# Softmax log-sum step rebuilt without the Ln activation: bit-pattern guess, Exp correction and a short series, one half on GpSimd and one on VectorE

A Trainium2 kernel in raw Bass, reviewed for correctness before it was run.

## The reference

~~~python
import numpy as np
import jax
import jax.numpy as jnp
def _softmax(x, axis=-1):
    return jax.nn.softmax(x, axis=axis)
def _gelu(x):
    return jax.nn.gelu(x, approximate=True)
def _silu(x):
    return jax.nn.silu(x)
def _sigmoid(x):
    return jax.nn.sigmoid(x)
def _layernorm(x, axis=-1, eps=1e-05):
    m = jnp.mean(x, axis=axis, keepdims=True)
    v = jnp.var(x, axis=axis, keepdims=True)
    return (x - m) / jnp.sqrt(v + eps)
def _scatter_add(tgt, idx, src, axis=0):
    return tgt.at[idx].add(src)
def _segment_sum(src, seg, n):
    return jax.ops.segment_sum(src, seg, n)
kernel_name = 'mk_sandwich_d1_jaxref_r4_3dfba7'
def setup_inputs(seed: int=0):
    np.random.seed(seed)
    _w = jnp.asarray
    def _L0_attn_setup():
        import jax, jax.numpy as jnp
        import numpy as np
        import math
        EMBED_DIM = 512
        NUM_HEADS = 16
        HEAD_DIM = EMBED_DIM // NUM_HEADS
        SCALE = 1.0 / math.sqrt(HEAD_DIM)
        _BASE = 2.0 ** (-2.0 ** (-(math.log2(NUM_HEADS) - 3)))
        ALIBI_SLOPES = np.array([_BASE ** i for i in range(1, NUM_HEADS + 1)], dtype=np.float32)
        key = jax.random.key(seed)
        ks = jax.random.split(key, 7)
        B, L, D, R_KV, R_Q = (2, 512, EMBED_DIM, 128, 384)
        std = 0.02
        return {'hidden_states': jax.random.normal(ks[0], (B, L, D), jnp.float32), 'Wq_down': jax.random.normal(ks[1], (R_Q, D), jnp.float32) * std, 'Wq_up': jax.random.normal(ks[2], (NUM_HEADS * HEAD_DIM, R_Q), jnp.float32) * std, 'Wkv_down': jax.random.normal(ks[3], (R_KV, D), jnp.float32) * std, 'k_up': jax.random.normal(ks[4], (NUM_HEADS, R_KV, HEAD_DIM), jnp.float32) * std, 'v_up': jax.random.normal(ks[5], (NUM_HEADS, R_KV, HEAD_DIM), jnp.float32) * std, 'Wo': jax.random.normal(ks[6], (D, D), jnp.float32) * std}
    _L0_attn_in = _L0_attn_setup()
    def _L0_ffn_setup():
        import jax, jax.numpy as jnp
        import numpy as np
        _FP4_LUT = jnp.array([0.0, 0.5, 1.0, 1.5, 2.0, 3.0, 4.0, 6.0, -0.0, -0.5, -1.0, -1.5, -2.0, -3.0, -4.0, -6.0], dtype=jnp.float32)
        GROUP_SIZE = 128
        EPS = 1e-06
        def _dequant_fp4(packed_i32, scales_f16, group_size):
            out_f, in_p = packed_i32.shape
            w = packed_i32.astype(jnp.uint32)
            shifts = jnp.arange(8, dtype=jnp.uint32) * 4
            nib = w[:, :, None] >> shifts & jnp.uint32(15)
            vals = _FP4_LUT[nib.astype(jnp.int32)].reshape(out_f, in_p * 8)
            s = scales_f16.astype(jnp.float32).T
            s_full = jnp.repeat(s, group_size, axis=1)
            return vals * s_full
        key = jax.random.key(seed)
        k1, k2, k3, k4, k5 = jax.random.split(key, 5)
        B, S, H, I = (4, 512, 512, 1408)
        x = jax.random.normal(k1, (B, S, H), dtype=jnp.float32)
        gate_up_packed = jax.random.randint(k2, (2 * I, H // 8), 0, 2147483647, dtype=jnp.int32)
        gate_up_scales = jax.random.uniform(k3, (H // GROUP_SIZE, 2 * I), dtype=jnp.float32).astype(jnp.float16)
        down_packed = jax.random.randint(k4, (H, I // 8), 0, 2147483647, dtype=jnp.int32)
        down_scales = jax.random.uniform(k5, (I // GROUP_SIZE, H), dtype=jnp.float32).astype(jnp.float16)
        return {'x': x, 'gate_up_packed': gate_up_packed, 'gate_up_scales': gate_up_scales, 'down_packed': down_packed, 'down_scales': down_scales}
    _L0_ffn_in = _L0_ffn_setup()
    _d = {'L0_attn_hidden_states': _L0_attn_in['hidden_states'], 'L0_attn_Wq_down': _L0_attn_in['Wq_down'], 'L0_attn_Wq_up': _L0_attn_in['Wq_up'], 'L0_attn_Wkv_down': _L0_attn_in['Wkv_down'], 'L0_attn_k_up': _L0_attn_in['k_up'], 'L0_attn_v_up': _L0_attn_in['v_up'], 'L0_attn_Wo': _L0_attn_in['Wo'], 'L0_ffn_gate_up_packed': _L0_ffn_in['gate_up_packed'], 'L0_ffn_gate_up_scales': _L0_ffn_in['gate_up_scales'], 'L0_ffn_down_packed': _L0_ffn_in['down_packed'], 'L0_ffn_down_scales': _L0_ffn_in['down_scales']}
    _x0 = _d['L0_attn_hidden_states']
    _d['L0_attn_hidden_states'] = jax.random.normal(jax.random.fold_in(jax.random.key(seed), 1), (16, 512, 512), dtype=_x0.dtype)
    del _x0
    return _d
def reference(L0_attn_hidden_states, L0_attn_Wq_down, L0_attn_Wq_up, L0_attn_Wkv_down, L0_attn_k_up, L0_attn_v_up, L0_attn_Wo, L0_ffn_gate_up_packed, L0_ffn_gate_up_scales, L0_ffn_down_packed, L0_ffn_down_scales):
    def _L0_attn_ref(hidden_states, Wq_down, Wq_up, Wkv_down, k_up, v_up, Wo):
        import jax, jax.numpy as jnp
        import numpy as np
        import math
        EMBED_DIM = 512
        NUM_HEADS = 16
        HEAD_DIM = EMBED_DIM // NUM_HEADS
        SCALE = 1.0 / math.sqrt(HEAD_DIM)
        _BASE = 2.0 ** (-2.0 ** (-(math.log2(NUM_HEADS) - 3)))
        ALIBI_SLOPES = np.array([_BASE ** i for i in range(1, NUM_HEADS + 1)], dtype=np.float32)
        B, L, D = hidden_states.shape
        q = hidden_states @ Wq_down.T @ Wq_up.T
        q = q.reshape(B, L, NUM_HEADS, HEAD_DIM).transpose(0, 2, 1, 3)
        c = hidden_states @ Wkv_down.T
        k = jnp.einsum('bsr,hrd->bhsd', c, k_up)
        v = jnp.einsum('bsr,hrd->bhsd', c, v_up)
        scores = jnp.einsum('bhqd,bhkd->bhqk', q, k) * SCALE
        pos = jnp.arange(L)
        dist = jnp.abs(pos[:, None] - pos[None, :]).astype(jnp.float32)
        slopes = jnp.asarray(ALIBI_SLOPES)
        scores = scores - slopes[None, :, None, None] * dist[None, None, :, :]
        causal = pos[:, None] >= pos[None, :]
        scores = jnp.where(causal[None, None], scores, -jnp.inf)
        attn = jax.nn.softmax(scores.astype(jnp.float32), axis=-1).astype(scores.dtype)
        out = jnp.einsum('bhqk,bhkd->bhqd', attn, v)
        out = out.transpose(0, 2, 1, 3).reshape(B, L, D)
        return out @ Wo.T
    def _L0_ffn_ref(x, gate_up_packed, gate_up_scales, down_packed, down_scales):
        import jax, jax.numpy as jnp
        import numpy as np
        _FP4_LUT = jnp.array([0.0, 0.5, 1.0, 1.5, 2.0, 3.0, 4.0, 6.0, -0.0, -0.5, -1.0, -1.5, -2.0, -3.0, -4.0, -6.0], dtype=jnp.float32)
        GROUP_SIZE = 128
        EPS = 1e-06
        def _dequant_fp4(packed_i32, scales_f16, group_size):
            out_f, in_p = packed_i32.shape
            w = packed_i32.astype(jnp.uint32)
            shifts = jnp.arange(8, dtype=jnp.uint32) * 4
            nib = w[:, :, None] >> shifts & jnp.uint32(15)
            vals = _FP4_LUT[nib.astype(jnp.int32)].reshape(out_f, in_p * 8)
            s = scales_f16.astype(jnp.float32).T
            s_full = jnp.repeat(s, group_size, axis=1)
            return vals * s_full
        I = gate_up_packed.shape[0] // 2
        w_gu = _dequant_fp4(gate_up_packed, gate_up_scales, GROUP_SIZE)
        w_down = _dequant_fp4(down_packed, down_scales, GROUP_SIZE)
        gate_up = jnp.einsum('bsh,oh->bso', x, w_gu)
        gate, up = (gate_up[..., :I], gate_up[..., I:])
        h = jax.nn.silu(gate) * up
        y = jnp.einsum('bsi,hi->bsh', h, w_down)
        rms = jnp.sqrt(jnp.mean(y * y, axis=-1, keepdims=True) + EPS)
        return y / rms
    x = L0_attn_hidden_states
    x = x + _layernorm(_L0_attn_ref(_layernorm(x, axis=-1), L0_attn_Wq_down, L0_attn_Wq_up, L0_attn_Wkv_down, L0_attn_k_up, L0_attn_v_up, L0_attn_Wo), axis=-1)
    x = x + _layernorm(_L0_ffn_ref(_layernorm(x, axis=-1), L0_ffn_gate_up_packed, L0_ffn_gate_up_scales, L0_ffn_down_packed, L0_ffn_down_scales), axis=-1)
    return x
_drawn_inputs = setup_inputs
def setup_inputs(seed=0):
    import zlib
    import numpy as np
    out = dict(_drawn_inputs(seed))
    spreads = {}
    factors = {'L0_attn_Wq_down': 4.225, 'L0_attn_Wq_up': 4.171, 'L0_attn_k_up': 4.197}
    for name, (base, spread) in spreads.items():
        noise = np.random.default_rng([zlib.crc32(name.encode()), seed]).standard_normal(out[name].shape)
        drawn = base * np.exp(spread * noise) if base else spread * noise
        out[name] = jnp.asarray(drawn.astype(out[name].dtype))
    for name, factor in factors.items():
        out[name] = (out[name] * factor).astype(out[name].dtype)
    return out
~~~

## The kernel before

This version passed the check below.

Parts that the change does not touch are left out, as marked.

~~~python
from contextlib import ExitStack
import concourse.bass as bass
import numpy as np
from concourse import mybir
B, L, D = 16, 512, 512
H, HD = 16, 32
RQ, RKV = 384, 128
I = 1408
P = 128
NT = L // P
KC = D // P
HG = P // HD
NG = H // HG
MI = I // P
GROUPS = D // P
UNITS = 2 * MI + MI
S_X, S_W, S_WQ, S_W4 = 2.0 ** 4, 2.0 ** 8, 2.0 ** 6, 2.0 ** 6
S_C, S_QK, S_V, S_H = 2.0 ** 4, 2.0 ** 4, 2.0 ** 6, 2.0 ** -8
S_SCORE = S_QK * S_QK
ROW_MAX = 1024.0
FP8_SCALE = 2.0 ** 6
EPS, RMS_EPS = 1e-5, 1e-6
COUNTS = {
    "dense": (0, 13, 43, 43), "freev": (0, 9, 31, 31), "freea": (0, 4, 12, 12), "spare": (0, 4, 8, 8),
    "sparefree": (0, 4, 8, 8), "hi": (0, 13, 17, 17),
    "mx": (0, 64, 64, 64), "low": (0, 64, 64, 64), "rowsum": (0, 64, 64, 64), "ln": (0, 2, 2, 2), "mh": (0, 2, 2, 2),
    "mt": (0, 2, 2, 2), "mrowc": (0, 2, 2, 2), "mrow": (0, 96, 96, 96),
    "st": (0, 64, 64, 64), "exp": (0, 64, 64, 64), "keep": (0, 16, 16, 16), "pv": (0, 16, 16, 16),
    "oh": (0, 4, 4, 4), "ol": (0, 4, 4, 4), "kst0": (0, 48, 48, 48), "kst1": (0, 48, 48, 48), "kst2": (0, 48, 48, 48), "kst3": (0, 48, 48, 48), "qstk0": (0, 192, 192, 192), "qstk1": (0, 192, 192, 192), "xin": (16, 16, 16, 0),
    "xres": (64, 0, 64, 64), "ln1": (4, 4, 4, 0), "ve": (1, 1, 7, 6), "rs": (1, 1, 7, 6),
    "add2": (0, 0, 4, 4), "ln3": (0, 0, 4, 4), "yn": (0, 0, 4, 4),
    "po": (0, 0, 4, 4), "out0": (16, 0, 32, 32), "out1": (16, 0, 32, 32), "tanh": (0, 0, 11, 11), "hh": (0, 0, 11, 11),
    "hl": (0, 0, 11, 11), "chain": (8, 20, 57, 49),
}
ATT_JOBS = {"C": 0, "Q": 1, "K": 3, "Q1": 7, "V": 9}
BOTH_JOBS = {"WO": 0, "C": 4, "Q": 5, "K": 7, "Q1": 11, "V": 13, "F": 17, "D": 17 + 2 * MI}
FFN_JOBS = {"WO": 0, "F": 4, "D": 4 + 2 * MI}
TAKES = {"WO": "a", "C": "v", "Q": "v", "K": "v", "Q1": "v", "V": "a", "F": "v", "D": "a"}
HALF = H * NT // 2
AHEAD = 46
SLOTS = ([((2 * s, 2 * s + 1), ()) for s in range(AHEAD // 2)] +
         [((AHEAD + s,), (s,)) for s in range(H * NT - AHEAD)] +
         [((), (H * NT - AHEAD + 2 * s, H * NT - AHEAD + 2 * s + 1)) for s in range(AHEAD // 2)])
NS = len(SLOTS)
LN_SPLIT, LN_ROWS, LN_COPY = (18, 42), (19, 43), (20, 44)
LN1_SLOT = 44
BEHIND = 4
THREE = 18
X_STAGES = 2
STEEP = 2
V_FIRST = 2
FIRST_UNITS = 4
UNIT_SLOT = [-1] * FIRST_UNITS + [2 * k for k in range(UNITS - FIRST_UNITS)]
DOWN_SLOT = 15
RING = 3
ACT_UNITS = [u for u in range(UNITS) if u < FIRST_UNITS or u % 2]
GU_PRODUCTS = 3 * KC
D_PRODUCTS = 3 * MI
D_FIRST = 18
F_FIRST = 24
D_TAIL = 12
PER_SLOT = [8] * (AHEAD // 2) + [5] * (H * NT - AHEAD) + [3.5] * (AHEAD // 2)
LN_AT = (16, 40)
PER_SLOT[17], PER_SLOT[18], PER_SLOT[41] = 11, 10, 11
UP_PRODUCTS = 2 * MI * GU_PRODUCTS
ALL_PRODUCTS = UP_PRODUCTS + NT * D_PRODUCTS
def cut(slot):
    todo = ALL_PRODUCTS - D_TAIL - F_FIRST
    return F_FIRST + int(todo * sum(PER_SLOT[:slot]) / sum(PER_SLOT) + 0.5)
def units_of(slot):
    return [u for u in range(UNITS) if UNIT_SLOT[u] == slot]
def act_units(u):
    return sum(1 for n in ACT_UNITS if n <= u)
def done(products):
    return next((s for s in range(NS) if cut(s + 1) >= products), NS) if products > F_FIRST else -2
# ... lines 76 to 79 left out
def layer_program(nc, x, wq_down, wq_up_t, wkv_down_t, k_up_t, v_up_t, wo_t, gu_packed, gu_scales,
# ... lines 81 to 83 left out
    ACT, ALU = mybir.ActivationFunctionType, mybir.AluOpType
    ctx = ExitStack()
    with ctx:
        def sb(name, shape, dt):
            return ctx.enter_context(nc.sbuf_tensor(name, shape, dt))
# ... lines 89 to 96 left out
        GUW, DNW = 2 * MI * (D // 8), KC * (I // 8)
        W, NSC = GUW + DNW, 2 * MI * GROUPS + KC * MI
# ... lines 99 to 127 left out
        AUG = 6
# ... lines 129 to 134 left out
        raw_wkv = raw[:, 8 * D:9 * D].rearrange("p (a b) -> p a b", a=KC)
        raw_wo = raw[:, 9 * D:13 * D].rearrange("p (a b) -> p a b", a=KC)
        mmax = sb("mmax", [P, L], bf16)
        tri_sb = sb("tri_sb", [P, P], f16)
        oc = sb("oc", [P, L], f32)
        id32 = sb("id32", [P, P], f32)
        id16 = sb("id16", [P, P], f16)
        idbig = sb("idbig", [P, P], f16)
        ncol = sb("ncol", [P, H * NT], f32)
        scol = sb("scol", [P, H * NT], f32)
        lcol = sb("lcol", [P, H * NT], f32)
        mh = sb("mh", [P, 2, 3 * HALF], f16)
        mrow = sb("mrow", [3 * HALF, 2, P], f16)
        half = sb("half", [P, NT], f32)
        st6 = {n: sb("st6_" + n, [P, NT, 6], f32) for n in ("ln1", "ln2", "ln3", "lo")}
        mv = {n: sb("mv_" + n, [P, NT, 2], f32) for n in ("ln1", "ln2", "ln3", "lo")}
        ve = {n: sb("ve_" + n, [P, NT], f32) for n in ("ln1", "ln2", "ln3", "lo")}
        rs = {n: sb("rs_" + n, [P, NT], f32) for n in ("ln1", "ln2", "ln3", "lo")}
        def ps(name):
            return ctx.enter_context(nc.psum_tensor(name, [P, 512], f32))
        dense = [ps(f"dense{i}") for i in range(3)]
        low_bank = [ps(f"low{i}") for i in range(2)]
        score = [ps(f"score{i}") for i in range(2)]
        psO = ps("psO")
        spare = low_bank + score
# ... lines 160 to 167 left out
        sem = {n: ctx.enter_context(nc.semaphore("s_" + n)) for n in COUNTS}
        s_wq = ctx.enter_context(nc.semaphore("s_wq"))
        s_w = ctx.enter_context(nc.semaphore("s_w"))
        s_wo = ctx.enter_context(nc.semaphore("s_wo"))
        s_gu = ctx.enter_context(nc.semaphore("s_gu"))
        s_dn = ctx.enter_context(nc.semaphore("s_dn"))
        s_dn_sc = ctx.enter_context(nc.semaphore("s_dn_sc"))
        s_dbits = ctx.enter_context(nc.semaphore("s_dbits"))
        s_wo_lo = ctx.enter_context(nc.semaphore("s_wo_lo"))
        s_id = ctx.enter_context(nc.semaphore("s_id"))
        s_zero_q = ctx.enter_context(nc.semaphore("s_zero_q"))
        s_zero_k = ctx.enter_context(nc.semaphore("s_zero_k"))
        s_const = ctx.enter_context(nc.semaphore("s_const"))
        s_aug = ctx.enter_context(nc.semaphore("s_aug"))
        s_passed_v = ctx.enter_context(nc.semaphore("s_passed_v"))
        s_passed_t = ctx.enter_context(nc.semaphore("s_passed_t"))
        s_mask = ctx.enter_context(nc.semaphore("s_mask"))
        s_half = ctx.enter_context(nc.semaphore("s_half"))
        s_bits = ctx.enter_context(nc.semaphore("s_bits"))
        s_prep_mm = ctx.enter_context(nc.semaphore("s_prep_mm"))
        s_prep_hi = ctx.enter_context(nc.semaphore("s_prep_hi"))
        s_prep_lo = ctx.enter_context(nc.semaphore("s_prep_lo"))
        s_raw_hi = ctx.enter_context(nc.semaphore("s_raw_hi"))
        s_raw_lo = ctx.enter_context(nc.semaphore("s_raw_lo"))
        s_blk = ctx.enter_context(nc.semaphore("s_blk"))
        s_own_hi = ctx.enter_context(nc.semaphore("s_own_hi"))
# ... lines 194 to 251 left out
        def _(pe):
# ... lines 253 to 288 left out
            def step(t, att, ffn, nxt):
# ... lines 290 to 387 left out
                def lse_rows(part):
                    dst = (psO, low_bank[0])[part]
                    pe.wait_ge(sem["mh"], val("mh", t, part + 1))
                    nc.tensor.transpose(dst[0:3 * HALF, 0:P // 2].bitcast(f16), mh[:, part, :],
                                        id16[:, :]).then_inc(sem["mt"], 1)
                def maximum(k):
# ... lines 394 to 398 left out
                    if k >= AHEAD:
                        pe.wait_ge(sem["rowsum"], val("rowsum", t, k - 1))
                    elif k >= 4:
                        pe.wait_ge(sem["rowsum"], val("rowsum", t, k - 3))
                    nc.tensor.matmul(mx_bank(k)[:, 0:P * (i + 1)], qst[0:P - 3, h, P * i:P * i + P],
                                     kst[0:P - 3, h, 0:P * (i + 1)], start=True, stop=True).then_inc(sem["mx"], 1)
                def transposed(e):
# ... lines 406 to 410 left out
                    if e == THREE + 2:
                        pe.wait_ge(sem["rowsum"], val("rowsum", t, H * NT))
                    elif e >= 2:
                        pe.wait_ge(sem["exp"], val("exp", t, e - 1 if e < THREE + 2 else e - 2))
                    ins = nc.tensor.matmul(st_bank(e)[:, 0:wide], kst[:, h, P * kt:P * kt + P],
                                     qst[:, h, P * kt:L], start=True, stop=h >= STEEP)
                    if h < STEEP:
                        ins = nc.tensor.matmul(st_bank(e)[:, 0:P], idbig[:, :], tri_sb[:, :], start=False, stop=True)
                    ins.then_inc(sem["st"], 1)
                def values(s):
                    g, kt = s // NT, s % NT
# ... lines 422 to 425 left out
                    for a in range(HG):
                        ins = nc.tensor.matmul(psO[HD * a:HD * a + HD, P * kt:L],
                                               v[:, kt, HD * (HG * g + a):HD * (HG * g + a) + HD],
                                               prob_of(s)[:, a, 0:wide], start=kt == 0, stop=kt == NT - 1)
                    ins.then_inc(sem["pv"], 1)
                if not att:
                    for m in range(MI):
# ... lines 433 to 472 left out
        def _(act):
            def prepare():
                act.wait_ge(s_w, 48)
                for dst, src in ((wkv[:, 0, :, :], raw_wkv), (kup[:, 0, :], raw_kup), (vup[:, 0, :], raw_vup)):
                    nc.scalar.activation(dst, src, ACT.Copy, scale=S_W).then_inc(s_raw_hi, 1)
                for c in range(KC):
                    act.wait_ge(s_prep_mm, c + 1)
                    nc.scalar.activation(wq[:, 0, c, :], wide_dense[c][:, :], ACT.Copy, scale=S_WQ).then_inc(s_prep_hi, 1)
            def unit(u):
                if u in ACT_UNITS:
                    act.wait_ge(s_prep_mm, KC + u + 1)
                    nc.scalar.activation(unit_dst(u, 0), dense[u % RING][:, :].rearrange("p (a b) -> p a b", a=4),
                                         ACT.Copy).then_inc(s_prep_hi, 1)
            def step(t, att, ffn, nxt):
                j = jobs(t)
                n_spare = [0]
                def high(n, dst, scale):
                    act.wait_ge(sem["dense"], val("dense", t, n + 1))
                    nc.scalar.activation(dst, bank(t, n)[:, :], ACT.Copy, scale=scale).then_inc(sem["hi"], 1)
                def high_spare(c, dst, scale):
                    n_spare[0] += 1
                    act.wait_ge(sem["spare"], val("spare", t, n_spare[0]))
                    nc.scalar.activation(dst, spare[c][:, :], ACT.Copy, scale=scale).then_inc(sem["hi"], 1)
                def tanh(m):
                    if m >= 2:
                        act.wait_ge(sem["hl"], val("hl", t, m - 1))
                    n = job_f(t, m, 0)
                    act.wait_ge(sem["dense"], val("dense", t, n + 1))
                    nc.scalar.activation(tb[:, m % 2, :], bank(t, n)[:, :], ACT.Tanh,
                                         scale=0.5 / (S_X * S_W4)).then_inc(sem["tanh"], 1)
                def o_copy(g):
                    act.wait_ge(sem["pv"], val("pv", t, NT * g + NT))
                    if g or not (isinstance(t, int) and t == 0):
                        act.wait_ge(sem["ol"], val("ol", t, g))
                    nc.scalar.activation(oc[:, :], psO[:, :], ACT.Copy).then_inc(sem["oh"], 1)
                def row_sum(k):
                    wide = P * (k % NT + 1)
                    act.wait_ge(sem["low"], val("low", t, k + 1))
                    nc.scalar.activation(mx_bank(k)[:, 0:wide], mx_bank(k)[:, 0:wide], ACT.Exp, scale=-1.0,
                                         bias=ncol[:, k:k + 1], accum_out=scol[:, k:k + 1]).then_inc(sem["rowsum"], 1)
                def log_sums(part):
                    act.wait_ge(sem["rowsum"], val("rowsum", t, HALF * (part + 1)))
                    nc.scalar.activation(lcol[:, HALF * part:HALF * part + HALF], scol[:, HALF * part:HALF * part + HALF],
                                         ACT.Ln).then_inc(sem["ln"], 1)
                def row_copy(part):
                    act.wait_ge(sem["mt"], val("mt", t, part + 1))
                    nc.scalar.activation(mrow[:, part, :], (psO, low_bank[0])[part][0:3 * HALF, 0:P // 2].bitcast(f16), ACT.Copy
                                         ).then_inc(sem["mrowc"], 1)
                def y_copy(i):
                    n = j["D"] + i
                    act.wait_ge(sem["dense"], val("dense", t, n + 1))
                    act.wait_ge(sem[f"out{i % 2}"], val(f"out{i % 2}", t, 16 * (i // 2)))
                    nc.scalar.activation(stage[:, i % 2, :], bank(t, n)[:, :], ACT.Copy).then_inc(sem["freea"], 1)
                if att:
                    for c in range(KC):
                        high_spare(c, xt[:, 0, c, :], S_X)
                if isinstance(t, int) and t == 0:
                    act.wait_ge(s_wo, 16)
                    nc.scalar.activation(wo[:, 0, :, :], raw_wo, ACT.Copy, scale=S_W).then_inc(s_raw_hi, 1)
                if ffn:
                    for i in range(NT):
                        n = j["WO"] + i
                        act.wait_ge(sem["dense"], val("dense", t, n + 1))
                        nc.scalar.activation(z[:, i, :], bank(t, n)[:, :], ACT.Copy).then_inc(sem["freea"], 1)
                if att:
# ... lines 538 to 548 left out
                    if ffn:
                        act.wait_ge(sem["add2"], val("add2", t, 4))
                    def v_copy(i):
                        n = j["V"] + i
                        act.wait_ge(sem["dense"], val("dense", t, n + 1))
                        nc.scalar.activation(v[:, i, :], bank(t, n)[:, :], ACT.Copy,
                                             scale=S_V / (S_C * S_W)).then_inc(sem["freea"], 1)
                    for i in range(V_FIRST):
                        v_copy(i)
# ... lines 558 to 569 left out
                if isinstance(t, int) and t == 0:
                    act.wait_ge(s_wo_lo, 1)
                    for u in units_of(-1):
                        unit(u)
                if ffn:
                    tanh(0)
                for slot, (low_tiles, exp_tiles) in enumerate(SLOTS):
                    for e in exp_tiles:
                        wide = L - P * (e // HG % NT)
                        act.wait_ge(sem["st"], val("st", t, e + 1))
                        nc.scalar.activation(prob_of(e // HG)[:, e % HG, 0:wide], st_bank(e)[:, 0:wide], ACT.Exp,
                                             scale=1.0 / S_SCORE).then_inc(sem["exp"], 1)
                    for k in low_tiles:
                        row_sum(k)
# ... lines 584 to 586 left out
                    for part in range(2):
                        if slot == LN_COPY[part]:
                            row_copy(part)
                    for e in exp_tiles:
                        if e % (HG * NT) == HG + 1 and e > HG * NT:
                            o_copy(e // (HG * NT) - 1)
                    if ffn:
                        for m in range(MI):
                            if m and slot == max(0, up_done(m, 0) + 1):
                                tanh(m)
                    for part in range(2):
                        if slot == LN_AT[part]:
                            log_sums(part)
                    if ffn:
                        for i in range(NT):
                            if slot == down_done(i) + 1:
                                y_copy(i)
                if ffn:
                    for i in range(NT):
                        if down_done(i) + 1 >= NS:
                            y_copy(i)
                o_copy(NG - 1)
            prepare()
            step(0, True, False, True)
            for t in range(1, B):
# ... lines 612 to 614 left out
        def _(dve):
            chain = [0]
            def link(t, ins):
                chain[0] += 1
                ins.then_inc(sem["chain"], 1)
            def apart():
                dve.sem_inc(s_passed_v, 1)
            def linked(t):
                dve.wait_ge(sem["chain"], chain[0] if t is None else val("chain", t, chain[0]))
            def moments(t, name, src, tiles, ready=None):
                for i in tiles:
                    if ready:
# ... lines 627 to 638 left out
            def prepare():
# ... lines 640 to 642 left out
                moments(None, "ln1", lambda i: xin[:, i, :], range(NT))
                nc.vector.tensor_scalar(ve["ln1"][:, :], mv["ln1"][:, :, 1], EPS, None, ALU.add).then_inc(sem["ve"], 1)
                dve.wait_ge(sem["rs"], 1)
                for i in range(NT):
                    normalise("ln1", xin[:, i, :], xin[:, i, :], i).then_inc(sem["ln1"], 1)
                for n, (dst, src, hi) in enumerate(((wkv[:, 1, :, :], raw_wkv, wkv[:, 0, :, :]),
                                                    (kup[:, 1, :], raw_kup, kup[:, 0, :]),
                                                    (vup[:, 1, :], raw_vup, vup[:, 0, :]))):
                    dve.wait_ge(s_raw_hi, n + 1)
                    nc.vector.scalar_tensor_tensor(dst, src, S_W, hi, ALU.mult, ALU.subtract).then_inc(s_raw_lo, 1)
                for c in range(KC):
                    dve.wait_ge(s_prep_hi, c + 1)
                    nc.vector.scalar_tensor_tensor(wq[:, 1, c, :], wide_dense[c][:, :], S_WQ, wq[:, 0, c, :],
                                                   ALU.mult, ALU.subtract).then_inc(s_prep_lo, 1)
            def decode(piece):
                ts = nc.vector.tensor_scalar
# ... lines 659 to 665 left out
                elif piece == 1:
                    dve.wait_ge(s_bits, 3)
                    ts(low3, words, 0x70707070, 2, ALU.bitwise_and, ALU.logical_shift_right).then_inc(s_bits, 1)
                    ts(sign, words, -0x7F7F7F80, None, ALU.bitwise_and).then_inc(s_bits, 1)
                else:
                    dve.wait_ge(s_bits, 5)
                    nc.vector.tensor_tensor(codes[:, 1, 0:GUW], low3, sign, ALU.bitwise_or).then_inc(s_bits, 1)
                    ts(sc32[:, 0:2 * MI * GROUPS], sc16[:, 0:2 * MI * GROUPS], FP8_SCALE * S_W4, None,
                       ALU.mult).then_inc(s_bits, 1)
            def decode_down():
                ts = nc.vector.tensor_scalar
# ... lines 677 to 684 left out
                ts(low3, words, 0x70707070, 2, ALU.bitwise_and, ALU.logical_shift_right).then_inc(s_dbits, 1)
                ts(sign, words, -0x7F7F7F80, None, ALU.bitwise_and).then_inc(s_dbits, 1)
                dve.wait_ge(s_dbits, 5)
                nc.vector.tensor_tensor(codes[:, 1, GUW:W], low3, sign, ALU.bitwise_or).then_inc(s_dbits, 1)
                dve.wait_ge(s_dn_sc, 16)
                ts(sc32[:, 2 * MI * GROUPS:NSC], sc16[:, 2 * MI * GROUPS:NSC], FP8_SCALE * S_W4, None,
                   ALU.mult).then_inc(s_dbits, 1)
            def unit(u):
                bank_ = dense[u % RING][:, :].rearrange("p (a b) -> p a b", a=4)
                if u in ACT_UNITS:
                    dve.wait_ge(s_prep_hi, KC + act_units(u))
                else:
                    dve.wait_ge(s_prep_mm, KC + u + 1)
                    nc.vector.tensor_scalar(unit_dst(u, 0), bank_, 1.0, None, ALU.mult).then_inc(s_own_hi, 1)
                    dve.wait_ge(s_own_hi, u + 1 - act_units(u))
                nc.vector.scalar_tensor_tensor(unit_dst(u, 1), bank_, 1.0, unit_dst(u, 0),
                                               ALU.mult, ALU.subtract).then_inc(s_prep_lo, 1)
            def step(t, att, ffn, nxt):
                j = jobs(t)
# ... lines 704 to 706 left out
                his = {"P1": 0, "C": 4, "Q": 5, "K": 7, "Q1": 11, "X2": 13 if att else 0}
                def low(kind, i, dst, scale, hi):
                    if kind in ("P1", "X2"):
                        n_spare[0] += 1
# ... lines 711 to 716 left out
                    dve.wait_ge(sem["hi"], val("hi", t, his[kind] + i + 1))
                    nc.vector.scalar_tensor_tensor(dst, src[:, :], scale, hi, ALU.mult, ALU.subtract).then_inc(done, 1)
                def ask_rstd(name):
                    n_ve[0] += 1
                    scale = {"ln1": 1.0, "ln2": (S_V * S_W) ** 2, "ln3": 1.0}[name]
                    nc.vector.tensor_scalar(ve[name][:, :], mv[name][:, :, 1], EPS * scale, None,
                                            ALU.add).then_inc(sem["ve"], 1)
                def gate(m):
                    n = job_f(t, m, 0)
                    dve.wait_ge(sem["tanh"], val("tanh", t, m + 1))
                    nc.vector.scalar_tensor_tensor(tb[:, m % 2, :], tb[:, m % 2, :], 1.0, bank(t, n)[:, :],
                                                   ALU.add, ALU.mult).then_inc(sem["freev"], 1)
                def up(m):
                    n = job_f(t, m, 1)
                    dve.wait_ge(sem["dense"], val("dense", t, n + 1))
                    taken(dve, t, job_f(t, m, 0))
                    nc.vector.scalar_tensor_tensor(tb[:, m % 2, :], tb[:, m % 2, :], S_H / (2 * (S_X * S_W4) ** 2),
                                                   bank(t, n)[:, :], ALU.mult, ALU.mult).then_inc(sem["freev"], 1)
                def h_high(m):
                    taken(dve, t, job_f(t, m, 1))
                    if m in (0, 2) and att:
                        name = "qstk0" if m == 0 else "qstk1"
                        dve.wait_ge(sem[name], val(name, t, 192))
                    if m == 8 and att:
                        stacked_k(dve, t)
                    nc.vector.tensor_scalar(ht[:, 0, m, :], tb[:, m % 2, :], 1.0, None, ALU.mult).then_inc(sem["hh"], 1)
                def o_split(g):
                    dve.wait_ge(sem["oh"], val("oh", t, g + 1))
                    link(t, nc.vector.tensor_scalar(ot[:, 0, g, :], oc[:, :], 1.0, None, ALU.mult))
                    linked(t)
                    nc.vector.scalar_tensor_tensor(ot[:, 1, g, :], oc[:, :], 1.0, ot[:, 0, g, :],
                                                   ALU.mult, ALU.subtract).then_inc(sem["ol"], 1)
                def lse_split(part):
                    at = slice(HALF * part, HALF * part + HALF)
                    h1, h2, h3 = (mh[:, part, HALF * n:HALF * n + HALF] for n in range(3))
                    dve.wait_ge(sem["ln"], val("ln", t, part + 1))
                    link(t, nc.vector.tensor_tensor(lcol[:, at], ncol[:, at], lcol[:, at], ALU.subtract))
                    linked(t)
                    link(t, nc.vector.tensor_scalar(h1, lcol[:, at], S_SCORE / ROW_MAX, None, ALU.mult))
                    linked(t)
                    link(t, nc.vector.scalar_tensor_tensor(lcol[:, at], lcol[:, at], S_SCORE / ROW_MAX, h1,
                                                           ALU.mult, ALU.subtract))
                    linked(t)
                    link(t, nc.vector.tensor_scalar(h2, lcol[:, at], 1.0, None, ALU.mult))
                    linked(t)
                    nc.vector.tensor_tensor(h3, lcol[:, at], h2, ALU.subtract).then_inc(sem["mh"], 1)
                def y_moments(i):
                    taken(dve, t, j["D"] + i)
                    moments(t, "lo", lambda i: stage[:, i % 2, :], [i])
                    mean, var, q = mv["lo"][:, i, 0:1], mv["lo"][:, i, 1:2], ve["lo"][:, i:i + 1]
                    link(t, nc.vector.tensor_tensor(q, mean, mean, ALU.mult))
                    linked(t)
                    link(t, nc.vector.tensor_scalar(q, q, EPS, EPS * RMS_EPS * (S_H * S_W4) ** 2, ALU.mult, ALU.add))
                    linked(t)
                    n_ve[0] += 1
                    nc.vector.scalar_tensor_tensor(q, var, 1.0 + EPS, q, ALU.mult, ALU.add).then_inc(sem["ve"], 1)
                def y_norm(i):
                    dve.wait_ge(sem["rs"], val("rs", t, n_y[0] + i + 1))
# ... lines 775 to 778 left out
                    nc.vector.tensor_scalar(stage[:, i % 2, :], stage[:, i % 2, :], rstd, q,
                                            ALU.mult, ALU.subtract).then_inc(sem["yn"], 1)
                if att:
                    for c in range(KC):
# ... lines 783 to 792 left out
                if ffn:
                    dve.wait_ge(sem["rs"], val("rs", t, 1))
                    dve.wait_ge(sem["xres"], val("xres", t, 0))
                    for i in range(NT):
                        nc.vector.scalar_tensor_tensor(x1[:, i, :], z[:, i, :], rs["ln2"][:, i:i + 1], x1[:, i, :],
                                                       ALU.mult, ALU.add).then_inc(sem["add2"], 1)
                    link(t, nc.vector.tensor_tensor(ve["ln2"][:, :], mv["ln2"][:, :, 0], rs["ln2"][:, :], ALU.mult))
                def q_low(g):
# ... lines 801 to 850 left out
                if isinstance(t, int) and t == 0:
                    dve.wait_ge(s_raw_hi, 4)
                    nc.vector.scalar_tensor_tensor(wo[:, 1, :, :].rearrange("p a b -> p (a b)"), raw[:, 9 * D:13 * D],
                                                   S_W, wo[:, 0, :, :].rearrange("p a b -> p (a b)"),
                                                   ALU.mult, ALU.subtract).then_inc(s_wo_lo, 1)
                    for u in units_of(-1):
                        unit(u)
# ... lines 858 to 861 left out
                for slot, (low_tiles, exp_tiles) in enumerate(SLOTS):
                    for k in low_tiles:
                        wide = P * (k % NT + 1)
                        dve.wait_ge(sem["mx"], val("mx", t, k + 1))
                        apart()
                        nc.vector.tensor_tensor_reduce(out=mx_bank(k)[:, 0:wide], in0=mx_bank(k)[:, 0:wide],
                                                       in1=mmax[:, L - wide:L], scale=-1.0 / S_SCORE, scalar=3e38,
                                                       op0=ALU.add, op1=ALU.min,
                                                       accum_out=ncol[:, k:k + 1]).then_inc(sem["low"], 1)
                    if isinstance(t, int) and t == 0 and slot:
                        for u in units_of(slot - 1):
                            unit(u)
                    if isinstance(t, int) and t == 0 and slot == DOWN_SLOT:
                        decode_down()
                    for part in range(2):
                        if slot == LN_SPLIT[part]:
                            lse_split(part)
                    for e in exp_tiles:
                        if e % (HG * NT) == HG + 1 and e > HG * NT:
                            o_split(e // (HG * NT) - 1)
                    if ffn:
                        for m in range(MI):
                            if m and slot == up_done(m, 0) + 2:
                                gate(m)
                            if slot == up_done(m, 1) + 2:
                                if m:
                                    up(m)
                                h_high(m)
                        for i in range(NT):
# ... lines 891 to 916 left out
        def _(pool):
            def power(t, name, k, i0=0, i1=NT):
                pool.wait_ge(sem["ve"], k if t is None else val("ve", t, k))
                nc.gpsimd.tensor_tensor(rs[name][:, i0:i1], ve[name][:, i0:i1], half[:, 0:i1 - i0],
                                        ALU.pow).then_inc(sem["rs"], 1)
            def unit(u):
                pool.wait_ge(s_bits, 7)
                if u >= 2 * MI:
                    pool.wait_ge(s_dbits, 7)
                if u >= RING:
                    pool.wait_ge(s_prep_mm, KC + u - RING + 1)
                src, scales = unit_src(u)
                nc.gpsimd.tensor_tensor(wblk[:, u % RING, :, :].rearrange("p g (j e) -> p e g j", e=2), src,
                                        scales.unsqueeze(1).unsqueeze(3).broadcast_to([P, 2, 4, 64]),
                                        ALU.mult).then_inc(s_blk, 1)
            def step(t, att, ffn, nxt):
                k = 0
# ... lines 934 to 936 left out
                    k = 2
                n_y = (2 if ffn else 0) + (1 if nxt else 0)
                def h_low(m):
                    if m == 0 and att:
                        stacked_k(pool, t)
                    pool.wait_ge(sem["hh"], val("hh", t, m + 1))
                    nc.gpsimd.tensor_tensor(ht[:, 1, m, :], tb[:, m % 2, :], ht[:, 0, m, :],
                                            ALU.subtract).then_inc(sem["hl"], 1)
                def y_add(i):
                    pool.wait_ge(sem["yn"], val("yn", t, i + 1))
                    nc.gpsimd.tensor_tensor(stage[:, i % 2, :], stage[:, i % 2, :], x1[:, i, :],
                                            ALU.add).then_inc(sem["po"], 1)
                def keep_causal(s):
                    pool.wait_ge(sem["exp"], val("exp", t, HG * s + HG))
                    diagonal = prob_of(s)[:, :, 0:P]
                    nc.gpsimd.affine_select(out=diagonal, in_=diagonal, compare_op=ALU.is_ge, fill=0.0, base=0,
                                            pattern=[[0, HG], [1, P]], channel_multiplier=-1).then_inc(sem["keep"], 1)
                if not att:
                    for m in range(MI):
                        h_low(m)
                    for i in range(NT):
                        power(t, "lo", n_y + i + 1, i, i + 1)
                        y_add(i)
                    return
                if isinstance(t, int) and t == 0:
                    for u in range(RING):
                        unit(u)
                for slot, (low_tiles, exp_tiles) in enumerate(SLOTS):
                    if isinstance(t, int) and t == 0:
                        for u in range(RING, UNITS):
                            if max(0, UNIT_SLOT[u - RING]) == slot:
                                unit(u)
                    for e in exp_tiles:
                        if e % HG == 1 and e > 1:
                            keep_causal(e // HG - 1)
                    if ffn:
                        for m in range(MI):
                            if slot == up_done(m, 1) + 2:
                                h_low(m)
                        for i in range(NT):
                            if slot == down_done(i) + 5:
                                y_add(i)
                            if slot == down_done(i) + 3:
                                power(t, "lo", n_y + i + 1, i, i + 1)
                    if nxt and slot == LN1_SLOT:
                        power(t, "ln1", n_y)
                keep_causal(NG * NT - 1)
                if ffn:
                    for i in range(NT):
                        if down_done(i) + 3 >= NS:
                            power(t, "lo", n_y + i + 1, i, i + 1)
                        if down_done(i) + 5 >= NS:
                            y_add(i)
            nc.gpsimd.memset(mmax[:, :], 0.0).then_inc(s_mask, 1)
            pool.wait_ge(s_mask, 1)
            nc.gpsimd.affine_select(out=mmax[:, :], in_=mmax[:, :], compare_op=ALU.is_ge, fill=-1e30, base=L - P,
                                    pattern=[[-1, L]], channel_multiplier=1).then_inc(s_mask, 1)
            pool.wait_ge(s_mask, 2)
            nc.gpsimd.memset(qst[96:P, :, :], 0.0).then_inc(s_zero_q, 1)
            pool.wait_ge(s_zero_q, 1)
            pool.wait_ge(s_half, 1)
            power(None, "ln1", 1)
            step(0, True, False, True)
# ... lines 1000 to 1003 left out
        def _(sp):
            rows = lambda a: a.rearrange("(i p) d -> p i d", p=P)
            def step(t, att, ffn, nxt):
                j = jobs(t)
                if att:
# ... lines 1009 to 1017 left out
                    for part in range(2):
# ... lines 1019 to 1022 left out
                        for n in range(3):
                            sp.dma_start(qst[P - 3 + n:P - 2 + n, H // 2 * part:H // 2 * part + H // 2, :]
                                         .rearrange("p h (i q) -> p (h i) q", q=P),
                                         mrow[HALF * n:HALF * n + HALF, part, :]).then_inc(sem["mrow"], 16)
                if isinstance(t, int) and t == 0:
                    sp.wait_ge(s_blk, UNITS)
# ... lines 1029 to 1086 left out
def kernel(L0_attn_hidden_states, L0_attn_Wq_down, L0_attn_Wq_up, L0_attn_Wkv_down, L0_attn_k_up, L0_attn_v_up,
# ... lines 1088 to 1103 left out
    aps = {n: nc.dram_tensor(n, v.shape, mybir.dt.from_np(v.dtype), kind="ExternalInput").ap() for n, v in arrays.items()}
    out = nc.dram_tensor("out", (B, L, D), mybir.dt.float32, kind="ExternalOutput").ap()
# ... lines 1106 to 1110 left out
~~~

## The change

The row-sum logarithm no longer uses `ACT.Ln`, so ScalarE can stay with Exp and Tanh and avoid table switches. The fp32 bits of each sum, read as an integer, give a guess within about 0.03. ScalarE computes `exp(-guess)`, and a fourth-order series of `s * exp(-guess) - 1` supplies the remainder. The first half of the tiles is finished on GpSimd at slot 16 and the second half on VectorE at slots 41 and 42. Scratch is borrowed from `scol` and from the first two thirds of `mh`.

~~~diff
--- before.py
+++ after.py
@@ -29,9 +29,9 @@
     "oh": (0, 4, 4, 4), "ol": (0, 4, 4, 4), "kst0": (0, 48, 48, 48), "kst1": (0, 48, 48, 48), "kst2": (0, 48, 48, 48), "kst3": (0, 48, 48, 48), "qstk0": (0, 192, 192, 192), "qstk1": (0, 192, 192, 192), "xin": (16, 16, 16, 0),
     "xres": (64, 0, 64, 64), "ln1": (4, 4, 4, 0), "ve": (1, 1, 7, 6), "rs": (1, 1, 7, 6),
     "add2": (0, 0, 4, 4), "ln3": (0, 0, 4, 4), "yn": (0, 0, 4, 4),
     "po": (0, 0, 4, 4), "out0": (16, 0, 32, 32), "out1": (16, 0, 32, 32), "tanh": (0, 0, 11, 11), "hh": (0, 0, 11, 11),
-    "hl": (0, 0, 11, 11), "chain": (8, 20, 57, 49),
+    "hl": (0, 0, 11, 11), "chain": (8, 22, 59, 51), "guess": (0, 2, 2, 2), "series": (0, 14, 14, 14),
 }
 ATT_JOBS = {"C": 0, "Q": 1, "K": 3, "Q1": 7, "V": 9}
 BOTH_JOBS = {"WO": 0, "C": 4, "Q": 5, "K": 7, "Q1": 11, "V": 13, "F": 17, "D": 17 + 2 * MI}
 FFN_JOBS = {"WO": 0, "F": 4, "D": 4 + 2 * MI}
@@ -41,9 +41,10 @@
 SLOTS = ([((2 * s, 2 * s + 1), ()) for s in range(AHEAD // 2)] +
          [((AHEAD + s,), (s,)) for s in range(H * NT - AHEAD)] +
          [((), (H * NT - AHEAD + 2 * s, H * NT - AHEAD + 2 * s + 1)) for s in range(AHEAD // 2)])
 NS = len(SLOTS)
-LN_SPLIT, LN_ROWS, LN_COPY = (18, 42), (19, 43), (20, 44)
+LN_SUMS, LN_SPLIT, LN_ROWS, LN_COPY = (16, 41), (16, 42), (19, 43), (20, 44)
+LN2 = 0.6931471805599453
 LN1_SLOT = 44
 BEHIND = 4
 THREE = 18
 X_STAGES = 2
@@ -59,9 +60,9 @@
 D_FIRST = 18
 F_FIRST = 24
 D_TAIL = 12
 PER_SLOT = [8] * (AHEAD // 2) + [5] * (H * NT - AHEAD) + [3.5] * (AHEAD // 2)
-LN_AT = (16, 40)
+LN_AT = (16, 41)
 PER_SLOT[17], PER_SLOT[18], PER_SLOT[41] = 11, 10, 11
 UP_PRODUCTS = 2 * MI * GU_PRODUCTS
 ALL_PRODUCTS = UP_PRODUCTS + NT * D_PRODUCTS
 def cut(slot):
@@ -143,8 +144,9 @@
         ncol = sb("ncol", [P, H * NT], f32)
         scol = sb("scol", [P, H * NT], f32)
         lcol = sb("lcol", [P, H * NT], f32)
         mh = sb("mh", [P, 2, 3 * HALF], f16)
+        mh32 = mh[:, :, 0:2 * HALF].bitcast(f32)
         mrow = sb("mrow", [3 * HALF, 2, P], f16)
         half = sb("half", [P, NT], f32)
         st6 = {n: sb("st6_" + n, [P, NT, 6], f32) for n in ("ln1", "ln2", "ln3", "lo")}
         mv = {n: sb("mv_" + n, [P, NT, 2], f32) for n in ("ln1", "ln2", "ln3", "lo")}
@@ -509,12 +511,12 @@
                     wide = P * (k % NT + 1)
                     act.wait_ge(sem["low"], val("low", t, k + 1))
                     nc.scalar.activation(mx_bank(k)[:, 0:wide], mx_bank(k)[:, 0:wide], ACT.Exp, scale=-1.0,
                                          bias=ncol[:, k:k + 1], accum_out=scol[:, k:k + 1]).then_inc(sem["rowsum"], 1)
-                def log_sums(part):
-                    act.wait_ge(sem["rowsum"], val("rowsum", t, HALF * (part + 1)))
-                    nc.scalar.activation(lcol[:, HALF * part:HALF * part + HALF], scol[:, HALF * part:HALF * part + HALF],
-                                         ACT.Ln).then_inc(sem["ln"], 1)
+                def inverse_guess(part):
+                    act.wait_ge(sem["guess"], val("guess", t, part + 1))
+                    nc.scalar.activation(mh32[:, part, :], lcol[:, HALF * part:HALF * part + HALF], ACT.Exp,
+                                         scale=-1.0).then_inc(sem["ln"], 1)
                 def row_copy(part):
                     act.wait_ge(sem["mt"], val("mt", t, part + 1))
                     nc.scalar.activation(mrow[:, part, :], (psO, low_bank[0])[part][0:3 * HALF, 0:P // 2].bitcast(f16), ACT.Copy
                                          ).then_inc(sem["mrowc"], 1)
@@ -595,9 +597,9 @@
                             if m and slot == max(0, up_done(m, 0) + 1):
                                 tanh(m)
                     for part in range(2):
                         if slot == LN_AT[part]:
-                            log_sums(part)
+                            inverse_guess(part)
                     if ffn:
                         for i in range(NT):
                             if slot == down_done(i) + 1:
                                 y_copy(i)
@@ -745,22 +747,40 @@
                     link(t, nc.vector.tensor_scalar(ot[:, 0, g, :], oc[:, :], 1.0, None, ALU.mult))
                     linked(t)
                     nc.vector.scalar_tensor_tensor(ot[:, 1, g, :], oc[:, :], 1.0, ot[:, 0, g, :],
                                                    ALU.mult, ALU.subtract).then_inc(sem["ol"], 1)
-                def lse_split(part):
+                def guess_logs(part):
+                    at = slice(HALF * part, HALF * part + HALF)
+                    dve.wait_ge(sem["rowsum"], val("rowsum", t, HALF * (part + 1)))
+                    nc.vector.tensor_scalar(lcol[:, at], scol[:, at].bitcast(i32), LN2 * 2.0 ** -23, 0.03 - 127 * LN2,
+                                            ALU.mult, ALU.add).then_inc(sem["guess"], 1)
+                def finish_logs(part):
                     at = slice(HALF * part, HALF * part + HALF)
                     h1, h2, h3 = (mh[:, part, HALF * n:HALF * n + HALF] for n in range(3))
+                    log, u, w = lcol[:, at], scol[:, at], mh32[:, part, :]
+                    scale = S_SCORE / ROW_MAX
                     dve.wait_ge(sem["ln"], val("ln", t, part + 1))
-                    link(t, nc.vector.tensor_tensor(lcol[:, at], ncol[:, at], lcol[:, at], ALU.subtract))
+                    link(t, nc.vector.tensor_tensor(u, u, w, ALU.mult))
+                    link(t, nc.vector.tensor_tensor(log, ncol[:, at], log, ALU.subtract))
                     linked(t)
-                    link(t, nc.vector.tensor_scalar(h1, lcol[:, at], S_SCORE / ROW_MAX, None, ALU.mult))
+                    link(t, nc.vector.tensor_scalar(w, u, -1.0, None, ALU.add))
                     linked(t)
-                    link(t, nc.vector.scalar_tensor_tensor(lcol[:, at], lcol[:, at], S_SCORE / ROW_MAX, h1,
-                                                           ALU.mult, ALU.subtract))
+                    link(t, nc.vector.tensor_scalar(u, u, -0.25, 0.25 + 1.0 / 3.0, ALU.mult, ALU.add))
                     linked(t)
-                    link(t, nc.vector.tensor_scalar(h2, lcol[:, at], 1.0, None, ALU.mult))
+                    link(t, nc.vector.tensor_tensor(u, u, w, ALU.mult))
                     linked(t)
-                    nc.vector.tensor_tensor(h3, lcol[:, at], h2, ALU.subtract).then_inc(sem["mh"], 1)
+                    for c in (-0.5, 1.0):
+                        link(t, nc.vector.scalar_tensor_tensor(u, u, c, w, ALU.add, ALU.mult))
+                        linked(t)
+                    link(t, nc.vector.tensor_tensor(log, log, u, ALU.subtract))
+                    linked(t)
+                    link(t, nc.vector.tensor_scalar(h1, log, scale, None, ALU.mult))
+                    linked(t)
+                    link(t, nc.vector.scalar_tensor_tensor(log, log, scale, h1, ALU.mult, ALU.subtract))
+                    linked(t)
+                    link(t, nc.vector.tensor_scalar(h2, log, 1.0, None, ALU.mult))
+                    linked(t)
+                    nc.vector.tensor_tensor(h3, log, h2, ALU.subtract).then_inc(sem["mh"], 1)
                 def y_moments(i):
                     taken(dve, t, j["D"] + i)
                     moments(t, "lo", lambda i: stage[:, i % 2, :], [i])
                     mean, var, q = mv["lo"][:, i, 0:1], mv["lo"][:, i, 1:2], ve["lo"][:, i:i + 1]
@@ -872,11 +892,12 @@
                         for u in units_of(slot - 1):
                             unit(u)
                     if isinstance(t, int) and t == 0 and slot == DOWN_SLOT:
                         decode_down()
-                    for part in range(2):
-                        if slot == LN_SPLIT[part]:
-                            lse_split(part)
+                    if slot == LN_SUMS[1]:
+                        guess_logs(1)
+                    if slot == LN_SPLIT[1]:
+                        finish_logs(1)
                     for e in exp_tiles:
                         if e % (HG * NT) == HG + 1 and e > HG * NT:
                             o_split(e // (HG * NT) - 1)
                     if ffn:
@@ -945,8 +966,49 @@
                 def y_add(i):
                     pool.wait_ge(sem["yn"], val("yn", t, i + 1))
                     nc.gpsimd.tensor_tensor(stage[:, i % 2, :], stage[:, i % 2, :], x1[:, i, :],
                                             ALU.add).then_inc(sem["po"], 1)
+                n_series = [0]
+                def term(ins):
+                    n_series[0] += 1
+                    ins.then_inc(sem["series"], 1)
+                def settled():
+                    pool.wait_ge(sem["series"], val("series", t, n_series[0]))
+                def guess_logs(part):
+                    at = slice(HALF * part, HALF * part + HALF)
+                    pool.wait_ge(sem["rowsum"], val("rowsum", t, HALF * (part + 1)))
+                    nc.gpsimd.tensor_scalar(lcol[:, at], scol[:, at].bitcast(i32), LN2 * 2.0 ** -23, 0.03 - 127 * LN2,
+                                            ALU.mult, ALU.add).then_inc(sem["guess"], 1)
+                def finish_logs(part):
+                    at = slice(HALF * part, HALF * part + HALF)
+                    h1, h2, h3 = (mh[:, part, HALF * n:HALF * n + HALF] for n in range(3))
+                    log, u, w = lcol[:, at], scol[:, at], mh32[:, part, :]
+                    pool.wait_ge(sem["ln"], val("ln", t, part + 1))
+                    term(nc.gpsimd.tensor_tensor(u, u, w, ALU.mult))
+                    term(nc.gpsimd.tensor_tensor(log, ncol[:, at], log, ALU.subtract))
+                    settled()
+                    term(nc.gpsimd.tensor_scalar(w, u, -1.0, None, ALU.add))
+                    settled()
+                    term(nc.gpsimd.tensor_scalar(u, u, -0.25, 0.25 + 1.0 / 3.0, ALU.mult, ALU.add))
+                    settled()
+                    term(nc.gpsimd.tensor_tensor(u, u, w, ALU.mult))
+                    settled()
+                    for c in (-0.5, 1.0):
+                        term(nc.gpsimd.tensor_scalar(u, u, c, None, ALU.add))
+                        settled()
+                        term(nc.gpsimd.tensor_tensor(u, u, w, ALU.mult))
+                        settled()
+                    term(nc.gpsimd.tensor_tensor(log, log, u, ALU.subtract))
+                    settled()
+                    term(nc.gpsimd.tensor_scalar(log, log, S_SCORE / ROW_MAX, None, ALU.mult))
+                    settled()
+                    term(nc.gpsimd.tensor_scalar(h1, log, 1.0, None, ALU.mult))
+                    settled()
+                    term(nc.gpsimd.tensor_tensor(log, log, h1, ALU.subtract))
+                    settled()
+                    term(nc.gpsimd.tensor_scalar(h2, log, 1.0, None, ALU.mult))
+                    settled()
+                    nc.gpsimd.tensor_tensor(h3, log, h2, ALU.subtract).then_inc(sem["mh"], 1)
                 def keep_causal(s):
                     pool.wait_ge(sem["exp"], val("exp", t, HG * s + HG))
                     diagonal = prob_of(s)[:, :, 0:P]
                     nc.gpsimd.affine_select(out=diagonal, in_=diagonal, compare_op=ALU.is_ge, fill=0.0, base=0,
@@ -965,8 +1027,11 @@
                     if isinstance(t, int) and t == 0:
                         for u in range(RING, UNITS):
                             if max(0, UNIT_SLOT[u - RING]) == slot:
                                 unit(u)
+                    if slot == LN_SUMS[0]:
+                        guess_logs(0)
+                        finish_logs(0)
                     for e in exp_tiles:
                         if e % HG == 1 and e > 1:
                             keep_causal(e // HG - 1)
                     if ffn:
~~~

## The check

The check is the build for the chip, then a run in the instruction-level simulator with its race detector on. The run must end, and the outputs must be finite and agree with the reference within bounds. The ways it can end:

A. it passes
B. a data race: two accesses to the same memory (SBUF, PSUM or DRAM) that nothing orders, a PSUM bank conflict among them
C. a semaphore race: a wait that different increments can meet, or an increment or clear that is not ordered with a wait and can change what the wait sees
D. deadlock or hang: instructions wait on each other for ever, whether the build finds the cycle, the simulator stops, or the run times out
E. NaN or inf turns up in an output or on the way
F. wrong values: finite, but they differ from the reference by more than the check allows
G. a read of memory that was never written or still holds another tile's data, or an access out of bounds
H. the build refuses the kernel: no space, an operand or instruction that the hardware rules do not allow, or a check of the builder such as low-precision accumulation
I. the chip stops the program with an error

## The review, before the run

**Counts against waits, `chain` (highest risk).** `linked(t)` waits for `val("chain", t, chain[0])`, whose base for a step is the sum of the `COUNTS` entries of earlier steps. Those entries must therefore equal the links actually issued.

The old row is `(8, 20, 57, 49)`. Preparation is 8, from the ln1 moments of four tiles. Step 0 is 20: two `lse_split` calls of 4 links, four `o_split` calls of 1, and 8 for the next ln1 moments. Steady minus last is 8, again the ln1 moments. The old row is exact.

The change removes both `lse_split` calls, which is 8 links. It adds one VectorE `finish_logs(1)`:
- `u*w` and `ncol - log`: 2
- `w = u - 1`: 3
- `u = -0.25u + ...`: 4
- `u*w`: 5
- the loop over `(-0.5, 1.0)`: 7
- `log - u`: 8
- `h1`: 9
- the residual: 10
- `h2`: 11

The last operation, `h3`, increments `mh`, and `guess_logs` increments `guess`. The net change is +3, so the row should be 23, 60, 52. The diff declares `(8, 22, 59, 51)`, which is +2.

Step 0 is unaffected because its base is the preparation count. It ends with `chain` at 8 + 23 = 31, while step 1 computes its base as 30. Every `linked(1)` is then satisfied one link early, by the link before the one it should cover. The lag grows by one per step, to 15 in step 15.

In step 1, `o_split` writes `ot[:, 0, g, :]`, calls `linked(t)`, then reads the same bytes. That wait is now met by the previous link. In `finish_logs(1)`, `u = u*w` can start while the write of `u` before it is in flight. The moments at the start of the step lose the same protection.

The Trainium skill's VectorE page says that the drain does not make a same-engine read after write safe and that a semaphore is needed. The semaphore here no longer supplies that order. The result is unordered accesses to SBUF, not a hang, because the waits are too low. Only VectorE increments `chain`, in order, so the wait itself is not ambiguous.

**Other counts.** GpSimd `term` runs 5 + 4 + 5 = 14 times, matching `series` 14. `guess` gets one increment from GpSimd and one from VectorE per step, matching 2. `mh`, `ln`, `mt` and `mrowc` stay at 2.

**Shared increments on `guess` and `mh`.** VectorE's part-1 increment needs rowsum 64, which ScalarE produces after its part-0 wait at slot 16. Its `mh` increment follows ScalarE's `row_copy(0)`, hence PE's first `mh` wait. Safe.

**Buffers.**
- `ncol`: GpSimd's read is ordered by low, then rowsum. The next overwrite follows mh, PE, then the next `mx`. Safe.
- `scol`, overwritten as `u`: the next `row_sum` follows `row_copy`, which waits on `mt`. Safe.
- `mh32` aliases `h1` and `h2`. The last read of `w` precedes the `h1` write and, on GpSimd, is settled. ScalarE's next write follows the PE transpose through `mt`. Safe.

**Deadlock.** Tiles 0 to 31 are finished by slot 15. Before ScalarE's slot-16 guess wait, the last tanh is m=5 at slot 14, needing `h_low(3)` on GpSimd at slot 11. Tile 63 is at slot 40, before VectorE's slot-41 guess. No cycle found.

**Numerics.** The guess error is about ±0.03. The coefficients give w − w²/2 + w³/3 − w⁴/4, with truncation near 5e-9. Rounding of the integer cancels because the same guess is used twice. The sign matches the old `ncol - ln(s)`.

**Shapes.** `mh32` is [P, 2, 32] fp32, and part 1 starts at byte 192, so it is aligned. `i32` is not visible in the shown lines; the integer mask code makes it likely to exist.

Least trust: the `chain` row of `COUNTS` against `finish_logs` on VectorE.

A 0.04, B 0.82, C 0.04, D 0.02, E 0.01, F 0.02, G 0.01, H 0.04, I 0.00

Forecast: B.

## The result

The version failed with a data race.

~~~text
RaceCondition: Single-core race (core 0)
READ(st6_ln2) without proper synchronization with prior op WRITE(st6_ln2) which is DVE instruction #268, but this READ is only synchronized with DVE instructions through #267.
Prior Instruction I-22732 : DVE BNStats wait:S[s_freea]>=8 out=[dt.float32@st6_ln2_set+18:[[24, 128], [1, 6]]] in=[dt.float32@arena_set+1536:[[13824, 128], [1, 512]]]  update:S[s_chain]++1
Current Instruction I-22738 : DVE BNStatsAggregate out=[dt.float32@mv_ln2_set+6:[[8, 128], [1, 2]]] in=[dt.float32@st6_ln2_set+18:[[24, 128], [1, 6]]]  update:S[s_chain]++1
~~~

## The repair

A later version passed the same check. Against the failing version:

~~~diff
--- before.py
+++ after.py
@@ -24,19 +24,19 @@
     "dense": (0, 13, 43, 43), "freev": (0, 9, 31, 31), "freea": (0, 4, 12, 12), "spare": (0, 4, 8, 8),
     "sparefree": (0, 4, 8, 8), "hi": (0, 13, 17, 17),
     "mx": (0, 64, 64, 64), "low": (0, 64, 64, 64), "rowsum": (0, 64, 64, 64), "ln": (0, 2, 2, 2), "mh": (0, 2, 2, 2),
     "mt": (0, 2, 2, 2), "mrowc": (0, 2, 2, 2), "mrow": (0, 96, 96, 96),
     "st": (0, 64, 64, 64), "exp": (0, 64, 64, 64), "keep": (0, 16, 16, 16), "pv": (0, 16, 16, 16),
     "oh": (0, 4, 4, 4), "ol": (0, 4, 4, 4), "kst0": (0, 48, 48, 48), "kst1": (0, 48, 48, 48), "kst2": (0, 48, 48, 48), "kst3": (0, 48, 48, 48), "qstk0": (0, 192, 192, 192), "qstk1": (0, 192, 192, 192), "xin": (16, 16, 16, 0),
     "xres": (64, 0, 64, 64), "ln1": (4, 4, 4, 0), "ve": (1, 1, 7, 6), "rs": (1, 1, 7, 6),
     "add2": (0, 0, 4, 4), "ln3": (0, 0, 4, 4), "yn": (0, 0, 4, 4),
     "po": (0, 0, 4, 4), "out0": (16, 0, 32, 32), "out1": (16, 0, 32, 32), "tanh": (0, 0, 11, 11), "hh": (0, 0, 11, 11),
-    "hl": (0, 0, 11, 11), "chain": (8, 22, 59, 51), "guess": (0, 2, 2, 2), "series": (0, 14, 14, 14),
+    "hl": (0, 0, 11, 11), "chain": (8, 23, 60, 52), "guess": (0, 2, 2, 2), "series": (0, 14, 14, 14),
 }
 ATT_JOBS = {"C": 0, "Q": 1, "K": 3, "Q1": 7, "V": 9}
 BOTH_JOBS = {"WO": 0, "C": 4, "Q": 5, "K": 7, "Q1": 11, "V": 13, "F": 17, "D": 17 + 2 * MI}
 FFN_JOBS = {"WO": 0, "F": 4, "D": 4 + 2 * MI}
 TAKES = {"WO": "a", "C": "v", "Q": "v", "K": "v", "Q1": "v", "V": "a", "F": "v", "D": "a"}
 HALF = H * NT // 2
 AHEAD = 46
 SLOTS = ([((2 * s, 2 * s + 1), ()) for s in range(AHEAD // 2)] +
          [((AHEAD + s,), (s,)) for s in range(H * NT - AHEAD)] +
~~~

## Why

**The fault.** The row `"chain": (8, 22, 59, 51)` in `COUNTS` does not match the number of links VectorE issues. `link` adds one to `sem["chain"]` and to the Python counter. `linked(t)` waits for `val("chain", t, chain[0])`, which adds the totals that `COUNTS` gives for earlier steps. The body of `val` is left out above. The diagnosis that it works this way rests on how the row is used and on the repair.

The count of the change, per step:
- Removed from VectorE: two `lse_split` calls of 4 links each, 8 in all.
- Added to VectorE: one `finish_logs(1)`. Its links are `u*w`, `ncol - log`, `w`, `u`, `u*w`, two in the loop over `(-0.5, 1.0)`, `log - u`, `h1`, the residual and `h2`, 11 in all. The last operation, `h3`, increments `mh`.
- VectorE's `guess_logs` increments `guess`, and GpSimd's half increments `series`, `guess` and `mh`. None of them touches `chain`.

The net change is +3, so `(8, 20, 57, 49)` should have become `(8, 23, 60, 52)`. The failing row adds only 2.

**From the count to the message.** Preparation is unchanged at 8, so step 0 waits correctly and ends with the semaphore at 8 + 23 = 31. Step 1 takes its base as 8 + 22 = 30, and each of its `linked` waits is met one link too soon.

The message belongs to step 1. Its BNStats waits for `freea` >= 8, which is 4 from step 0 plus the four `WO` copies of step 1. It writes `st6_ln2` at element 18, and with 6 elements per tile that is tile 3. It reads the arena at 1536, which is 3 × 512. The aggregate reads those same 6 elements and writes `mv_ln2` at 6, which is 3 × 2.

The detector says the read is ordered after VectorE instruction #267 only, while the write is #268. That is a shortfall of exactly one link. It fits four BNStats followed by one wait and four aggregates: tiles 0 to 2 are covered and tile 3 is not. The lines of `moments` that would show this order are left out.

**The repair.** Only the `chain` row changes. With 23, the base of step 1 becomes 31, so the wait before the aggregates needs the link of #268 itself. With 60, the steady steps no longer add one more to the shortfall each time. By the same arithmetic the shortfall would have been 15 in step 15, but the run stopped in step 1, so that is not run.

The entry 52, for step 15, is the true count too. No line shown tells whether any wait depends on it.

This is a cure. The semaphore wait now blocks until the producing instruction has completed, and the new values equal the increments issued, so no wait asks for more than will come.

`guess`, `series`, the bit-pattern guess, the GpSimd half, the aliasing of `mh32` with `h1` and `h2`, and the new slot numbers all stay as they were in the version that passed. None of them needed a change for the check to pass.

**Not settled.** Whether the new logarithm would have stayed within the bounds under the short waits is not run. Whether any other access after this one in step 1 was also short of a link is not shown by the run. The detector reported one pair and stopped.

## On a chip

Harm is possible on a chip: the Trainium skill's VectorE page says that the flush after each VectorE instruction does not make a same-engine read after write safe, and that stale reads were measured without a semaphore. The reported pair may be shielded if the aggregates of other tiles run in between, since one intervening VectorE instruction removed the effect there, but the series in `finish_logs` reads `u` in the instruction right after its write and has no such shield in step 1. No chip run is shown.

## The review in hindsight

The review named the line, the mechanism and the letter. The deciding step was to recount `chain` instead of trusting the edited row. It first showed that the old 20 was exact (8 from `lse_split`, 4 from `o_split`, 8 from the ln1 moments). It then listed the 11 links of `finish_logs` on VectorE and got +3 against the declared +2. Its row of 23, 60 and 52 is the repair.

It also derived the direction. A total that is too small makes each wait pass early, so it expected unordered SBUF accesses and no hang. "satisfied one link early" is what the tool prints as #267 against #268.

Its worked examples were `o_split` and `finish_logs(1)`, while the pair reported came from "The moments at the start of the step", which it named last. They run before both in the step, so the detector reaches them first. This affects neither the cause nor the letter.

## What to carry to other kernels

When a kernel keeps a hand-written table of semaphore increments per step, recount every entry after operations move between engines or change in number: subtract the links removed, add the links issued, and count an operation that increments another semaphore in that semaphore's row instead. A step's total that is too small does not touch that step's own waits and lets the waits of later steps pass early, which can be a race; here it was one, and not a hang. Program order on VectorE does not replace such a wait for a read after a write.
